# A change to a kernel

A Trainium2 kernel in raw Bass. Each change is traced through the code before it is run; then its result is given, and at the end why.

## The inputs

From the reference program:

~~~python
kernel_name = 'mk_hybrid_d1_jaxref_r8_0cd0e3'
~~~

The reference program's inputs, by name, type and shape:

~~~text
L0_attn_a_x: float32 [4, 512, 128]
L0_attn_a_proj_w: float32 [2, 128, 512]
L0_attn_a_proj_b: float32 [2, 512]
L0_attn_a_reto_w: float32 [2, 128, 128]
L0_attn_a_reto_b: float32 [2, 128]
L0_attn_a_ln1_g: float32 [2, 128]
L0_attn_a_ln1_b: float32 [2, 128]
L0_attn_a_ln2_g: float32 [2, 128]
L0_attn_a_ln2_b: float32 [2, 128]
L0_attn_a_ffn1_w: float32 [2, 128, 512]
L0_attn_a_ffn1_b: float32 [2, 512]
L0_attn_a_ffn2_w: float32 [2, 512, 128]
L0_attn_a_ffn2_b: float32 [2, 128]
L0_attn_a_lnf_g: float32 [128]
L0_attn_a_lnf_b: float32 [128]
L0_attn_b_Wq: float32 [16, 128, 8]
L0_attn_b_Wk: float32 [16, 128, 8]
L0_attn_b_Wv: float32 [16, 128, 8]
L0_attn_b_Wo: float32 [128, 128]
L0_attn_b_bo: float32 [128]
L0_ffn_gate_w: float32 [128, 8]
L0_ffn_w1: float32 [8, 128, 512]
L0_ffn_w3: float32 [8, 128, 512]
L0_ffn_w2: float32 [8, 512, 128]
~~~

## The kernel

This version passes the check below. Parts that the changes do not touch are left out, as marked.

~~~python
from contextlib import ExitStack
import numpy as np
import concourse.bass as bass
from concourse import mybir
ALU = mybir.AluOpType
ACT = mybir.ActivationFunctionType
F32 = mybir.dt.float32
BF16 = mybir.dt.bfloat16
F16 = mybir.dt.float16
I32 = mybir.dt.int32
AX_X = mybir.AxisListType.X
P = 128
D = 128
NT = 16
SEQ = 4
TPS = NT // SEQ
L = TPS * P
LAYERS = 2
H = 16
HD = D // H
# ... lines 21 to 28 left out
NP3 = 3
KQ = NP3 * NP3 * HD
# ... lines 31 to 44 left out
PICKS = 2
NTL = PICKS * NT + E - 1
# ... lines 47 to 58 left out
def constants():
# ... lines 60 to 75 left out
    c[:, C_TOK:C_TOK + NT] = FIRST + PICKS * (P * np.arange(NT)[None, :] + i[:, None])
# ... lines 77 to 90 left out
def stat_plan():
# ... lines 92 to 101 left out
    return {key: b for b, key in enumerate(plan)}
# ... lines 103 to 117 left out
def ring_plan():
# ... lines 119 to 145 left out
    return {key: k for k, key in enumerate(plan)}
# ... lines 147 to 165 left out
def pair_plan():
    plan = LEAD_USES + [use for s in range(SEQ) for v in range(NV) for use in slot_uses(s, v)] + LAST_USES
    return {key: k for k, key in enumerate(plan)}
# ... lines 169 to 174 left out
def mixer_kernel(nc, a_x, a_const, a_decay, a_proj_w, a_proj_bc, a_proj_bq, a_kv_b, a_reto_w, a_reto_b, a_lng, a_lnb,
                 a_lnf, a_ffn1_w, a_ffn1_b, a_ffn2_w, a_ffn2_b, a_wqkv, a_wo, a_bo,
                 a_gate_w, a_w1, a_w3, a_w2, a_out):
    with ExitStack() as ctx:
# ... lines 179 to 182 left out
        def sem(name):
            return ctx.enter_context(nc.semaphore(name))
# ... lines 185 to 206 left out
        w2b = tuple(w.rearrange("p (f n) -> p f n", f=FB)
                    for w in (ffn_w[:, 0, 0, :], ffn_w[:, 0, 1, :], ffn_w[:, 1, 1, :]))
        xb = proj_w[:, :, :].rearrange("p l n -> p (l n)")[:, 0:XB * XROW].rearrange(
            "p (b c) -> p b c", b=XB)
        x16 = kv_b[:, :, :].rearrange("p l n -> p (l n)")[:, 0:2 * D].bitcast(F16).rearrange(
            "p (b c) -> p b c", b=2)
        X = sb("X", [P, NT, D])
        R = sb("R", [P, NT, D])
        xn = sb("xn", [P, NT, D])
        xT = sb("xT", [P, 2, L])
        str_ = sb("str_", [P, TPS, 6])
        mvr = sb("mvr", [P, 2, TPS, 2])
        nrm = sb("nrm", [P, 2, 4, TPS])
        st6 = sb("st6", [P, 2 * TPS, 6])
        mv = sb("mv", [P, 2 * TPS, 2])
        rs = sb("rs", [P, 3, 2 * TPS])
        pm = sb("pm", [P, 4, 8 * P])
        pt = pm[:, :, :].rearrange("p b (k n) -> p b k n", k=2)
        pmf = pm[:, :, :].rearrange("p b n -> p (b n)")
        eT = pmf[:, 0:2 * F].rearrange("p (a f n) -> p a f n", a=2, f=FB)
# ... lines 227 to 234 stand in the diff
            "p (j b g a x) -> p j b g a x", j=TPS, b=2, g=2, a=NG)
        work = va[:, :, :, :].rearrange("p j a x -> p (j a x)")
        sxT = work[:, 0:2 * L].rearrange("p (a n) -> p a n", a=2)
        qgT = work[:, 2 * L:4 * L].rearrange("p (a n) -> p a n", a=2)
        vp = work[:, 4 * L:4 * L + 2 * NG * 40 * HG].rearrange("p (b a x) -> p b a x", b=2, a=NG)
        xrow1 = work[:, 4 * L:4 * L + NT * XROW].rearrange("p (t c) -> p t c", t=NT)
        ysb = work[:, 4 * L + NT * XROW:4 * L + NT * XROW + YB * D].rearrange("p (b n) -> p b n", b=YB)
        qkf = sb("qkf", [P, 2, L])
        qkt_att = R[:, 0:2 * TPS, :].rearrange("p (a i) n -> p a (i n)", a=2)
        qkp = sb("qkp", [P, NP3, 2, L], BF16)
        qst = sb("qst", [P, 2, H * L], BF16)
        kst = sb("kst", [P, 2, H * L], BF16)
        qx = kst[:, 1, :].bitcast(F32).rearrange("p (b j n) -> p b j n", b=2, j=HG)
        kf = qkp[:, :, :, :].rearrange("p i q n -> p (i q n)").bitcast(F32)[:, 0:2 * L].rearrange(
            "p (b n) -> p b n", b=2)
        hT = qst[:, 1, :].bitcast(F32).rearrange("p (a f n) -> p a f n", a=2, f=FB)
        raw = tuple(stack[:, 0, :].bitcast(F32) for stack in (qst, kst))
        stage = tuple(raw[2 * e // E][:, e % (E // 2) * 2 * F:(e % (E // 2) + 1) * 2 * F] for e in range(E))
        all_sums = wall32[:, 0:2 * F]
        xrow0 = raw[0][:, 0:NT * XROW].rearrange("p (t c) -> p t c", t=NT)
        vs = sb("vs", [P, 2, TPS * D])
        fills = vs[0:KS - KQ, 0, :]
# ... lines 257 to 271 left out
        mxT = late[0:NP3 * HG, 3 * L:3 * L + L // 2].bitcast(BF16)
        mxf = late[:, 3 * L + L // 2:3 * L + L // 2 + TPS * NP3 * HG].rearrange("p (i w) -> p i w", i=TPS)
# ... lines 274 to 277 left out
        scratch = tuple(R[:, c * TPS:(c + 1) * TPS, :].rearrange("p k n -> p (k n)") for c in (0, 2))
# ... lines 279 to 286 left out
        sl = sb("sl", [P, PICKS, TPS])
        idx = sb("idx", [P, NT, PICKS], I32)
        e2 = sb("e2", [P, 2, TPS])
        w12 = sb("w12", [P, NT, PICKS])
        slot_ = [x[:, 0:TPS * E].rearrange("p (k e) -> p k e", k=TPS) for x in scratch]
        hit_ = [x[:, TPS * E:TPS * E * (1 + PICKS)].rearrange("p (r k e) -> p r k e", r=PICKS, k=TPS)
                for x in scratch]
        tail = late[:, L:2 * L]
        after = tail[:, 0:NTL * E].rearrange("p (t e) -> p t e", e=E)
# ... lines 296 to 315 left out
        mxb = sb("mxb", [P, TPS, NP3, HG], BF16)
# ... lines 317 to 319 left out
        parts_dram = nc.dram_tensor("parts_dram", (2, 2, 5, P, L), BF16, kind="Internal").ap()
        rows_dram = nc.dram_tensor("rows_dram", (SPARE + P, XROW), F32, kind="Internal").ap()
        outs_dram = nc.dram_tensor("outs_dram", (FIRST + 2 * PICKS * ROWS, D), F32, kind="Internal").ap()
# ... lines 323 to 356 left out
        idf_sb = sem("idf_sb")
        y_out = [sem(f"y_out{b}") for b in range(YB)]
        yk_in = [sem(f"yk_in{b}") for b in range(4)]
        out_done = sem("out_done")
        filled = sem("filled")
        stack_fill = sem("stack_fill")
        parts_out = sem("parts_out")
        st_in = [[sem(f"st_in{b}_{g}") for g in range(NG)] for b in range(2)]
        st_zero = (sem("st_zeroa"), sem("st_zerob"))
        max_in = sem("max_in")
        v_chain = sem("v_chain")
        p_chain = sem("p_chain")
        xn_ready = sem("xn_ready")
        first_sb = sem("first_sb")
        stats_sb = sem("stats_sb")
        nrm_sb = sem("nrm_sb")
        xn_act = sem("xn_act")
        ring_ps = sem("ring_ps")
        ring_sb = (sem("ring_sba"), sem("ring_sbb"))
        pair_ps = sem("pair_ps")
# ... lines 377 to 382 stand in the diff
        kv_sb = sem("kv_sb")
        vp_sb = sem("vp_sb")
        kg_sb = sem("kg_sb")
        sc_ps = sem("sc_ps")
        pm_sb = sem("pm_sb")
        re_ps = sem("re_ps")
        rg_sb = sem("rg_sb")
        dst_sb = sem("dst_sb")
        state_sb = sem("state_sb")
        ro_ps = sem("ro_ps")
        ro_up = sem("ro_up")
        reto_added = sem("reto_added")
        ffn2_added = sem("ffn2_added")
        bo_added = sem("bo_added")
        shift_sb = sem("shift_sb")
        lg_d = sem("lg_d")
        routed = sem("routed")
        va_zero = sem("va_zero")
        lg_e = sem("lg_e")
        w_hi = sem("w_hi")
        w_lo = sem("w_lo")
# ... lines 404 to 408 left out
        m2_up = sem("m2_up")
# ... lines 410 to 418 left out
        A = LAYERS * SEQ
        def wait_ring(eng, *key):
            eng.wait_ge(freed(*key), RING[key] // 2 + 1)
        def freed(*key):
            return ring_sb[RING[key] % 2]
        def wait_pair(eng, *key):
            eng.wait_ge(pair_sb[PAIR[key] % 2], PAIR[key] // 2 + 1)
# ... lines 426 to 435 left out
        def wait_front(eng, what, c):
            if c >= A + 2:
                wait_pair(eng, what, c - A)
            else:
                wait_ring(eng, *front_key(what, c))
        @block.sync
        def _(sp):
            x_t = a_x.rearrange("(t p) d -> p t d", p=P)
            sp.dma_start(X[:, 0:TPS, :], x_t[:, 0:TPS, :]).then_inc(in_x[0], 16)
            sp.dma_start(lng[:, :], a_lng).then_inc(in_ret, 16)
            sp.dma_start(lnb[:, :], a_lnb).then_inc(in_ret, 16)
            sp.dma_start(proj_bc[:, :, :], a_proj_bc.rearrange("p (l c) -> p l c", l=LAYERS)).then_inc(in_ret, 16)
            sp.dma_start(proj_bq[:, :, :], a_proj_bq.rearrange("p (l j) -> p l j", l=LAYERS)).then_inc(in_ret, 16)
            sp.dma_start(proj_w[:, :, :], a_proj_w.rearrange("l d n -> d l n")).then_inc(in_ret, 16)
            sp.dma_start(kv_b[:, :, :], a_kv_b.partition_broadcast(P)).then_inc(in_ret, 16)
            for s in (2, 3):
                sp.dma_start(X[:, TPS * s:TPS * s + TPS, :], x_t[:, TPS * s:TPS * s + TPS, :]).then_inc(in_x[s], 16)
            sp.dma_start(reto_w[:, :, :], a_reto_w.rearrange("l d n -> d l n")).then_inc(in_reto, 16)
            sp.dma_start(reto_b[:, :, :], a_reto_b.partition_broadcast(P)).then_inc(in_reto, 16)
            sp.dma_start(lnf[:, :, :], a_lnf.partition_broadcast(P)).then_inc(in_ffn, 16)
            sp.dma_start(ffn1_w, a_ffn1_w.rearrange("l d n -> d l n")).then_inc(in_ffn, 16)
            sp.dma_start(ffn1_b[:, :, :], a_ffn1_b.rearrange("p (l f) -> p l f", l=LAYERS)).then_inc(in_ffn, 16)
            for layer in range(LAYERS):
                sp.dma_start(ffn2_w[:, layer, :, :],
                             a_ffn2_w[layer].rearrange("(f p) n -> p f n", p=P)).then_inc(in_ffn, 16)
            sp.dma_start(ffn2_b[:, :, :], a_ffn2_b.partition_broadcast(P)).then_inc(in_ffn, 16)
            sp.dma_start(gate_w[:, :], a_gate_w).then_inc(in_ffn, 16)
# ... lines 463 to 475 stand in the diff
                sp.dma_start(parts_dram[b, :, 2].rearrange("q p n -> p q n"), qkp[:, 2, :, :]).then_inc(parts_out, 16)
                sp.wait_ge(parts_out, 4 * 16 * (s + 1))
# ... lines 478 to 486 stand in the diff
                        for stack, which, first in ((qst, 0, 0), (kst, 1, u)):
                            part = parts_dram[b, which, first:first + NP3].rearrange("i p n -> (i p) n")
                            part = part.rearrange("(k h) n -> k (h n)", h=H)
                            sp.dma_start(stack[r, b, o], part[:, o]).then_inc(st_in[b][g], 16)
            def largest_weights():
                sp.wait_ge(w_max, E)
                sp.dma_start(amax_dram, amax[:, :]).then_inc(amax_out, 16)
                sp.wait_ge(amax_out, 16)
                sp.dma_start(all_sums.rearrange("p (r e) -> p r e", e=E),
                             amax_dram.partition_broadcast(P)).then_inc(amax_in, 16)
            def pad_rows():
                sp.wait_ge(pad_sb, 2)
                sp.dma_start(rows_dram.rearrange("(b p) c -> p b c", p=P),
                             pad[:, :].unsqueeze(1).to_broadcast([P, SPARE // P + 1, XROW])).then_inc(pad_out, 16)
            def experts(m):
                def rows_in(n):
                    k = m * NTL + n
                    if k >= XB:
                        sp.wait_ge(xt_ps, k - XB + 1)
                        sp.wait_ge(ids_sb, k - XB + 1)
                    code = sp.value_load(codes[0:1, n:n + 1], min_val=0, max_val=E * SPARE + E - 1)
                    expert = sp.snap(code % E)
                    row = sp.snap(code // E)
                    sp.dma_start(xb[:, k % XB, :], rows_dram[bass.ds(row, P), :]).then_inc(x_in[k % XB], 16)
                    return expert
                def w2_load(n, e):
                    k = m * NTL + n
                    if k >= WB2:
                        sp.wait_ge(m2_ps, k - WB2 + 1)
                    sp.dma_start(w2b[k % WB2], a_w2[bass.ds(e, 1), :, :].rearrange("a (f p) d -> p (a f) d", p=P)
                                 ).then_inc(w2_in[k % WB2], 16)
                sp.wait_ge(tables, m + 1)
                sp.wait_ge(rows_out, 16 * PICKS * NT * (m + 1))
                expert = [rows_in(n) for n in range(AHEAD)]
                for n in range(NTL):
                    w2_load(n, expert[n])
                    if (m, n) == (0, 2):
                        sp.dma_start(bo[:, :], a_bo.partition_broadcast(P)).then_inc(in_att, 16)
                    if n + AHEAD < NTL:
                        expert.append(rows_in(n + AHEAD))
                for b in range(YB):
                    sp.wait_ge(y_out[b], 16 * len(range(b, (m + 1) * NTL, YB)))
# ... lines 529 to 537 stand in the diff
            sp.wait_ge(w_lo, E)
            sp.wait_ge(sc_ps, 2 * LAST)
            sp.wait_ge(stats_sb, STAT[(LNM1, SEQ - 1)] + 1)
            sp.dma_start(wqkv, a_wqkv.rearrange("c d n -> d c n")).then_inc(in_att, 16)
            sp.dma_start(wo, a_wo).then_inc(in_att, 16)
            experts(0)
            for s in range(SEQ):
                stacks(s)
            experts(1)
            o_t = a_out.rearrange("(t p) d -> p t d", p=P)
            for s in range(SEQ):
                sp.wait_ge(m2_up, SEQ + s + 1)
                sp.dma_start(o_t[:, TPS * s:TPS * s + TPS, :], X[:, TPS * s:TPS * s + TPS, :]).then_inc(out_done, 16)
            sp.wait_ge(out_done, 16 * SEQ)
        @block.gpsimd
        def _(pool):
            nc.gpsimd.memset(vp, 0.0).then_inc(filled, 1)
            pool.wait_ge(filled, 1)
            def constant_rows():
                nc.gpsimd.memset(fills, 0.0).then_inc(filled, 1)
                pool.wait_ge(filled, 2)
                nc.gpsimd.memset(ones[0:NP3, :], 1.0).then_inc(filled, 1)
            def part_rests(s):
                pool.wait_ge(q3_sb, s)
                wait_front(pool, "k", A + s)
                nc.gpsimd.tensor_tensor(qkt_att, qkf[:, :, :], qkp[:, 0, :, :], ALU.subtract).then_inc(qt_sb, 1)
                pool.wait_ge(q2_sb, s + 1)
                nc.gpsimd.tensor_tensor(qkp[:, 2, :, :], qkt_att, qkp[:, 1, :, :], ALU.subtract).then_inc(q3_sb, 1)
            def link(ins):
                p_chain_n[0] += 1
                ins.then_inc(p_chain, 1)
                pool.wait_ge(p_chain, p_chain_n[0])
# ... lines 570 to 591 left out
            def add_reto(c):
# ... lines 593 to 596 left out
                add_bias(R, c % SEQ, reto_b[:, c // SEQ, :]).then_inc(reto_added, 1)
            def add_ffn2(c):
                pool.wait_ge(xn_act, STAT[ln_up(c)] + 1)
                add_bias(R, c % SEQ, ffn2_b[:, c // SEQ, :]).then_inc(ffn2_added, 1)
            def add_bo(s):
                pool.wait_ge(in_att, in_att_n)
                pool.wait_ge(xn_act, STAT[(LNC, s)] + 1)
                add_bias(X, s, bo[:, :]).then_inc(bo_added, 1)
# ... lines 605 to 613 left out
            def add_shift(s):
                r = slice(TPS * s, TPS * s + TPS)
                pool.wait_ge(xn_ready, s + 1)
                nc.gpsimd.tensor_tensor(X[:, r, :], X[:, r, :], lnf[:, 1, :].unsqueeze(1).to_broadcast([P, TPS, D]),
                                        ALU.add).then_inc(shift_sb, 1)
            def scatter_rows(m, s):
# ... lines 620 to 625 left out
                for k in range(TPS):
                    t = TPS * s + k
                    for r in range(PICKS):
# ... lines 629 to 692 left out
        def _(dve):
            chain = [0]
            def link(ins):
                chain[0] += 1
                ins.then_inc(v_chain, 1)
                dve.wait_ge(v_chain, chain[0])
            def bc(ap, shape, axis):
                return ap.unsqueeze(axis).to_broadcast(shape)
            def first_sums(s):
                for k in range(TPS):
                    ins = nc.vector.bn_stats(st6[:, k, :], X[:, TPS * s + k, :])
# ... lines 704 to 707 left out
            def first_factors(s):
# ... lines 709 to 720 left out
                for out, o in ((xn, TPS), (R, 0)):
                    for k in range(TPS):
                        t = TPS * s + k
                        ins = nc.vector.tensor_scalar(out[:, t, :], X[:, t, :], mv[:, k, 0:1], y[:, o + k:o + k + 1],
                                                      ALU.subtract, ALU.mult)
                ins.then_inc(xn_ready, 1)
            def inverse_deviations(tiles):
                link(nc.vector.tensor_scalar(rs[:, 0, 0:tiles], mv[:, 0:tiles, 1], EPS, None, ALU.add))
                return inverse_roots(tiles)
            def inverse_roots(tiles):
                v, y, z = (rs[:, i, 0:tiles] for i in range(3))
# ... lines 732 to 754 left out
                if b >= 1:
                    dve.wait_ge(nrm_sb, b)
                if b >= 2:
                    dve.wait_ge(xn_act, b - 1)
                v, y = (nrm[:, b % 2, k, :] for k in range(2))
                link(nc.vector.tensor_scalar(v, mvr[:, b % 2, :, 1], EPS, None, ALU.add))
                link(nc.vector.tensor_scalar(y.bitcast(I32), v.bitcast(I32), -0.5, float(0x5f3759df),
                                             ALU.mult, ALU.add))
            def better_guess(b):
                v, y, z = (nrm[:, b % 2, k, :] for k in range(3))
                link(nc.vector.tensor_tensor(z, y, y, ALU.mult))
                link(nc.vector.scalar_tensor_tensor(out=z, in0=z, scalar=-0.5, in1=v, op0=ALU.mult, op1=ALU.mult))
                link(nc.vector.scalar_tensor_tensor(out=y, in0=z, scalar=1.5, in1=y, op0=ALU.add, op1=ALU.mult))
            def factor_times_mean(b):
                y, w = nrm[:, b % 2, 1, :], nrm[:, b % 2, 3, :]
                nc.vector.scalar_tensor_tensor(out=w, in0=y, scalar=-1.0, in1=mvr[:, b % 2, :, 0], op0=ALU.mult,
                                               op1=ALU.mult).then_inc(nrm_sb, 1)
            def row_sums(src, s):
                for k in range(TPS):
                    ins = nc.vector.bn_stats(st6[:, TPS + k, :], src[:, TPS * s + k, :])
                link(ins)
# ... lines 776 to 785 stand in the diff
                link(nc.vector.tensor_scalar(amax[:, :], amax[:, :], 1e-30, None, ALU.max))
                link(nc.vector.tensor_scalar(wexp[:, :].bitcast(I32), amax[:, :].bitcast(I32), 0x7f800000, None,
                                             ALU.bitwise_and))
                nc.vector.tensor_scalar(wscale[:, :].bitcast(I32), wexp[:, :].bitcast(I32), -1.0,
                                        float(268 << 23), ALU.mult, ALU.add)
                nc.vector.tensor_scalar(winv[:, :].bitcast(I32), wexp[:, :].bitcast(I32), -float(26 << 23), None,
                                        ALU.add).then_inc(w_scaled, 1)
            def low_weight(e):
                dve.wait_ge(w_hi, e + 1)
                nc.vector.scalar_tensor_tensor(
                    out=wall[:, e, 1, :, :].rearrange("p w n -> p (w n)"), in0=stage[e],
                    scalar=wscale[:, e:e + 1], in1=wall[:, e, 0, :, :].rearrange("p w n -> p (w n)"),
                    op0=ALU.mult, op1=ALU.subtract).then_inc(w_lo, 1)
            def blocks():
                def keys_values(t):
                    dve.wait_ge(kv_ps, t + 1)
                    if t >= 2:
                        dve.wait_ge(re_ps, t - 1)
                        dve.wait_ge(kg_sb, t - 1)
                        dve.wait_ge(vp_sb, t - 1)
                    nc.vector.tensor_tensor(kvb[:, t % 2, :], PC[:, 0, 0:2 * D], kv_b[:, t // NT, :],
                                            ALU.add).then_inc(kv_sb, 1)
                def decay_q(c):
# ... lines 809 to 811 left out
                    nc.vector.tensor_tensor(
                        qgT[:, c % 2, :].rearrange("p (t n) -> p t n", t=TPS),
                        qkf[:, c % 2, :].rearrange("p (t n) -> p t n", t=TPS),
                        bc(const[:, C_GQ:C_GQ + P], [P, TPS, P], 1), ALU.mult).then_inc(qg_sb, 1)
                def decay_scores(t, u):
                    dve.wait_ge(sc_ps, 2 * t + u + 1)
                    src = PA if u == 0 else PB
                    nc.vector.tensor_tensor(pm[:, 2 * (t % 2) + u, :],
# ... lines 820 to 847 left out
                def add_out(t):
# ... lines 849 to 851 left out
                    nc.vector.tensor_tensor(R[:, r, :], PC[:, 0, 2 * D:3 * D], R[:, r, :], ALU.add).then_inc(ro_up, 1)
                def sums(t):
                    dve.wait_ge(ro_up, t + 1)
                    ins = nc.vector.bn_stats(str_[:, t % TPS, :], R[:, t % NT, :])
# ... lines 856 to 864 left out
                for t in range(LAST + 2):
# ... lines 866 to 890 left out
                    if u == 0 and 3 <= n < SEQ + 3:
                        row_sums(R, n - 3)
# ... lines 893 to 912 left out
            def add_ffn(c):
# ... lines 914 to 917 left out
                nc.vector.tensor_tensor(R[:, r, :], ring_bank[k % 2][:, :].rearrange("p (k n) -> p k n", k=TPS),
                                        R[:, r, :], ALU.add).then_inc(freed("down", c), 1)
                wait_ring(dve, "down", c)
            def leave_sums(*seqs):
                for i, s in enumerate(seqs):
                    for k in range(TPS):
                        ins = nc.vector.bn_stats(st6[:, TPS * i + k, :], R[:, TPS * s + k, :])
# ... lines 925 to 929 left out
            def leave_rows(*seqs):
                y = rs[:, 1, :]
                for i, s in enumerate(seqs):
                    for k in range(TPS):
                        t = TPS * s + k
                        ins = nc.vector.scalar_tensor_tensor(
                            out=xn[:, t, :], in0=R[:, t, :], scalar=mv[:, TPS * i + k, 0:1], in1=lnf[:, 0, :],
                            op0=ALU.subtract, op1=ALU.mult)
                link(ins)
                dve.wait_ge(shift_sb, seqs[-1] + 1)
                for i, s in enumerate(seqs):
                    for k in range(TPS):
                        t = TPS * s + k
                        ins = nc.vector.scalar_tensor_tensor(
                            out=X[:, t, :], in0=xn[:, t, :], scalar=y[:, TPS * i + k:TPS * i + k + 1],
                            in1=X[:, t, :], op0=ALU.mult, op1=ALU.add)
                link(ins)
                for i, s in enumerate(seqs):
                    for k in range(TPS):
                        ins = nc.vector.bn_stats(st6[:, TPS * i + k, :], X[:, TPS * s + k, :])
# ... lines 950 to 996 left out
            def less_largest(m, s):
# ... lines 998 to 1002 left out
                nc.vector.tensor_tensor(lgd[:, :, :] if m == 1 else all_exps[:, s, :, :], lg[:, :, :], bc(lgm[:, :], [P, TPS, E], 2),
                                        ALU.subtract).then_inc(lg_d, 1)
# ... lines 1005 to 1013 left out
            def ranks(m, s):
# ... lines 1015 to 1020 left out
                nc.vector.tensor_scalar(taken[:, c % 2, :].rearrange("p (k e) -> p k e", k=TPS), ranks_of(m, s),
                                        float(PICKS), None, ALU.is_lt).then_inc(routed, 1)
# ... lines 1023 to 1029 left out
            def all_shares():
# ... lines 1031 to 1036 left out
                link(nc.vector.reciprocal(w12[:, :, 0], total))
                nc.vector.tensor_tensor(w12[:, :, 1], w12[:, :, 0], second, ALU.mult)
            def pick_shares(m, s):
# ... lines 1040 to 1049 left out
                link(nc.vector.reciprocal(w12[:, r, 0], e2[:, 1, :]))
                nc.vector.tensor_tensor(w12[:, r, 1], w12[:, r, 0], e2[:, 0, :], ALU.mult)
            def pick_slots(m, s):
# ... lines 1053 to 1057 left out
                if s == 0:
                    link(nc.vector.tensor_copy(base[:, 0, :], const[:, C_EOFF:C_EOFF + E]))
                    nc.vector.tensor_scalar(xrow_[m][:, :, D + 1:XROW],
                                            const[:, C_TOK:C_TOK + NT].unsqueeze(2), float(m * PICKS * ROWS), None,
# ... lines 1062 to 1068 left out
                for i in range(PICKS):
# ... lines 1070 to 1075 left out
            def low_rows(m, s):
# ... lines 1077 to 1079 left out
                nc.vector.scalar_tensor_tensor(out=parts_[m][:, r, 1, :], in0=xn[:, r, :], scalar=XSCALE,
                                               in1=parts_[m][:, r, 0, :], op0=ALU.mult,
                                               op1=ALU.subtract)
            def tile_tables(m):
                if m == 1:
                    dve.wait_ge(m1_ps, NTL)
                link(nc.vector.tensor_tensor(cex, base[:, (m * SEQ + SEQ) % 2, :], const[:, C_EOFF:C_EOFF + E],
                                             ALU.subtract))
# ... lines 1088 to 1098 left out
                link(nc.vector.tensor_tensor(tb, iota, tb, ALU.subtract))
# ... lines 1100 to 1107 left out
            def experts(m):
# ... lines 1109 to 1122 left out
                        dve.wait_ge(m1_si, k - 1)
                        dve.wait_ge(m1_sb, k - 1)
                    nc.vector.tensor_copy(invb[:, k % 2:k % 2 + 1], winv[:, bass.ds(e, 1)])
                    nc.vector.tensor_copy(
                        wbuf[:, k % 2, :, :, :].rearrange("p i w n -> p (i w n)").unsqueeze(1),
                        wall[:, bass.ds(e, 1), :, :, :].rearrange("p a i w n -> p a (i w n)")).then_inc(wb_sb, 1)
                def hidden(k):
                    dve.wait_ge(m1_si, k + 1)
                    dve.wait_ge(m1_ps, k + 1)
                    if k >= 2:
                        dve.wait_ge(m2_ps, k - 1)
                    nc.vector.scalar_tensor_tensor(
                        out=eT[:, k % 2, :, :].rearrange("p f n -> p (f n)"), in0=PB[:, k % 2, :],
                        scalar=invb[:, k % 2:k % 2 + 1], in1=silu_a[:, k % 2, :], op0=ALU.mult,
                        op1=ALU.mult).then_inc(m1_sb, 1)
                def expert_out(n):
                    k = m * NTL + n
                    if k >= YB:
                        dve.wait_ge(y_out[k % YB], 16 * (k // YB))
                    dve.wait_ge(m2_ps, k + 1)
# ... lines 1143 to 1157 stand in the diff
                    if m == 0 and s < 2:
                        row_sums(X, s)
                        means(LNC, s)
                        mean_factors(STAT[(LNC, s)])
                if m == 0:
                    leave_and_route()
                    routing_tables()
                else:
                    route(m, SEQ - 1)
                    choose_slots(m, SEQ - 1)
                tile_tables(m)
                if m == 0:
                    all_shares()
                expert_weights(0, expert_of(0))
                e = expert_of(1)
                for n in range(NTL):
                    if n + 1 < NTL:
                        expert_weights(n + 1, e)
                    if n + 2 < NTL:
                        e = expert_of(n + 2)
# ... lines 1178 to 1186 left out
            def attention():
                def spread_values(s, b):
                    wait_front(dve, "v", A + s)
# ... lines 1190 to 1202 left out
                def minus_max(g):
# ... lines 1204 to 1208 left out
                    link(nc.vector.scalar_tensor_tensor(out=mxr[:, :, :], in0=rmax[:, :, :], scalar=-1.0,
                                                        in1=mxb[:, :, 0, :], op0=ALU.mult, op1=ALU.subtract))
                    link(nc.vector.tensor_copy(mxb[:, :, 1, :], mxr[:, :, :]))
                    link(nc.vector.tensor_tensor(mxb[:, :, 2, :], mxr[:, :, :], mxb[:, :, 1, :], ALU.subtract))
                    nc.vector.tensor_copy(mxf.rearrange("p i (w h) -> p i w h", w=NP3),
# ... lines 1214 to 1227 left out
                def add_out(s):
# ... lines 1229 to 1232 left out
                    nc.vector.tensor_tensor(X[:, r, :], PA[:, n % 2, :].rearrange("p (i n) -> p i n", i=TPS),
                                            X[:, r, :], ALU.add).then_inc(pair_sb[n % 2], 1)
                def out_sums(s):
                    wait_pair(dve, "wo", s)
                    row_sums(X, s)
# ... lines 1238 to 1250 left out
                for s in range(SEQ):
                    for v in range(NV):
# ... lines 1253 to 1257 left out
                        if s == 0 and v in (3, 11):
                            row_sums(X, 2 + v // GV)
# ... lines 1260 to 1300 left out
        def _(act):
            def ring(*key):
                act.wait_ge(ring_ps, RING[key] + 1)
                return ring_bank[RING[key] % 2][:, :]
            def turn(n, s, src):
                dst_ = xT[:, xt_buffer(n, s), :]
                if n in (LNM1, LNC, LNM2):
                    return nc.scalar.activation(dst_, src, ACT.Copy)
                return nc.scalar.activation(dst_, src, ACT.Identity, bias=lnb[:, n - 1:n], scale=lng[:, n - 1:n])
            def queries(c, src):
                if c >= 2:
                    act.wait_ge(sc_ps, 2 * TPS * (c - 1))
                    act.wait_ge(qg_sb, c - 1)
                for j in range(HG):
                    nc.scalar.activation(qx[:, c % 2, j, :], src, ACT.Identity, bias=proj_bq[:, c // SEQ, j:j + 1],
                                         scale=const[:, C_QM + j:C_QM + j + 1])
                return nc.scalar.activation(qkf[:, c % 2, :], src, ACT.Identity, bias=proj_bc[:, c // SEQ, 0:1])
            def keys(c, src):
                return nc.scalar.activation(kf[:, c % 2, :], src, ACT.Identity, bias=proj_bc[:, c // SEQ, 1:2])
            def first_part(s, which, src):
                if which == 0:
                    act.wait_ge(qg_sb, A)
                    if s >= 1:
                        act.wait_ge(parts_out, 4 * 16 * s)
                        act.wait_ge(qt_sb, s)
                for o in (qkf[:, which, :], qkp[:, 0, which, :]):
# ... lines 1327 to 1334 stand in the diff
                q, k = (queries, keys) if c < A else (lambda c, src: first_part(c - A, 0, src),
                                                      lambda c, src: first_part(c - A, 1, src))
                q(c, ring("q", c)).then_inc(freed("q", c), 1)
# ... lines 1338 to 1343 stand in the diff
                if s >= 2:
                    act.wait_ge(va_sb, s - 1)
                else:
                    act.wait_ge(stack_fill, 4 * 16)
                return nc.scalar.activation(vs[:, s % 2, :], src, ACT.Copy)
            def plain_turn(n, s):
                turn(n, s, ring("turn", n, s)).then_inc(freed("turn", n, s), 1)
            def logits(m, s):
                plain_turn((LNM1, LNM2)[m], s)
                keep_logits(m, s).then_inc(freed("router", m, s), 1)
            def keep_logits(m, s, src=None):
                c = m * SEQ + s
                if src is None:
                    src = ring("router", m, s)
                if c >= 1:
                    act.wait_ge(routed, c)
                return nc.scalar.activation(lg[:, :, :].rearrange("p k e -> p (k e)"), src[:, 0:TPS * E], ACT.Copy)
            def exp_all():
                act.wait_ge(lg_d, SEQ)
                e = all_exps.rearrange("p s k e -> p (s k e)")
# ... lines 1364 to 1367 left out
            def keep_counts(m, s, src=None):
# ... lines 1369 to 1372 left out
                return nc.scalar.activation(cnt_[m], src[:, 0:(TPS + 1) * E], ACT.Copy)
            def high_rows(m, s):
                r = slice(TPS * s, TPS * s + TPS)
                act.wait_ge(xn_act, STAT[((LNM1, LNM2)[m], s)] + 1)
                if m == 1:
                    act.wait_ge(rows_out, 16 * PICKS * NT)
                else:
                    act.wait_ge(w_lo, E)
                nc.scalar.activation(parts_[m][:, r, 0, :], xn[:, r, :], ACT.Copy, scale=XSCALE).then_inc(hi_sb, 1)
# ... lines 1382 to 1387 left out
            def high_weight(e):
# ... lines 1389 to 1391 left out
                nc.scalar.activation(wall[:, e, 0, :, :].rearrange("p w n -> p (w n)"), stage[e], ACT.Copy,
                                     scale=wscale[:, e:e + 1]).then_inc(w_hi, 1)
            def normalize(n, s):
                b = STAT[(n, s)]
                act.wait_ge(nrm_sb, b + 1)
                src = X if n in (LNM1, LNC, LNM2) else R
# ... lines 1398 to 1402 left out
            def first_rows(s):
                act.wait_ge(first_sb, s)
                for out, o in ((xn, TPS), (R, 0)):
                    for k in range(TPS):
                        t = TPS * s + k
                        ins = nc.scalar.activation(out[:, t, :], X[:, t, :], ACT.Identity,
# ... lines 1409 to 1458 left out
            def stack_constants(i):
                stack, fill = ((qst, zeros), (kst, ones))[i % 2]
                if i == 0:
                    act.wait_ge(filled, 3)
                    act.wait_ge(rows_out, 16 * PICKS * NT)
                    act.wait_ge(w_lo, E)
                act.dma_start(stack[KQ:KS, i // 2, :].rearrange("r (h n) -> r h n", h=H),
                              fill.unsqueeze(1).to_broadcast([KS - KQ, H, L])).then_inc(stack_fill, 16)
            def experts(m):
                def tile_turned(k):
# ... lines 1469 to 1471 left out
                    nc.scalar.activation(x16[:, k % 2, :], ring_bank[k % 2][:, 0:D].bitcast(F16),
                                         ACT.Copy).then_inc(xt_sb, 1)
# ... lines 1474 to 1489 left out
                    keep_counts(0, 2).then_inc(freed("count", 0, 2), 1)
                    normalize(LNM1, 3)
                    logits(0, 3)
                    high_rows(0, 3)
                    keep_counts(0, 3).then_inc(freed("count", 0, 3), 1)
                    exp_all()
                else:
                    normalize(LNM2, SEQ - 1)
                    logits(m, SEQ - 1)
                    exp_logits(m, SEQ - 1)
                    high_rows(m, SEQ - 1)
                    keep_counts(m, SEQ - 1).then_inc(freed("count", m, SEQ - 1), 1)
                tile_turned(m * NTL)
                for k in range(m * NTL, (m + 1) * NTL):
                    if k + 1 < (m + 1) * NTL:
                        tile_turned(k + 1)
                    gate(k)
                    if m == 0 and k % 4 == 2 and k // 4 < 4:
                        stack_constants(k // 4)
                if m == 0:
# ... lines 1510 to 1516 stand in the diff
                        what, s = use[:2]
                        if what in ("max", "tr", "wo"):
                            continue
                        n = PAIR[use]
                        act.wait_ge(pair_ps, n + 1)
                        src = PA[:, n % 2, :]
                        if what == "mx":
                            if s >= 1:
                                act.wait_ge(max_in, 16 * s)
                            ins = nc.scalar.activation(mxT, src[0:NP3 * HG, :], ACT.Copy)
                        if what == "turn":
                            ins = turn(LNC, s, src)
                        if what == "mt":
                            ins = turn(LNM2, s, src)
                        if what == "rt":
                            ins = keep_logits(1, s, src)
                        if what == "ct":
                            ins = keep_counts(1, s, src)
                        if what == "q":
                            ins = first_part(s, 0, src)
# ... lines 1537 to 1540 left out
                        if what == "ao":
                            ins = nc.scalar.activation(aoT, src, ACT.Copy)
# ... lines 1543 to 1545 left out
                def maxima(g):
# ... lines 1547 to 1549 left out
                    act.dma_start(qst[KQ:KQ + NP3, b, o:o + HG * L], mxT).then_inc(max_in, 16)
                def weighted_out(s, b):
# ... lines 1552 to 1554 left out
                    nc.scalar.activation(aor[:, b, :], (P6, P7)[b][:, :], ACT.Copy).then_inc(ao_raw, 1)
# ... lines 1556 to 1565 left out
                act.wait_ge(m2_up, SEQ)
                for s in range(SEQ):
                    for v in range(NV):
# ... lines 1569 to 1574 left out
                        if v == NV - 2 and s + 2 < SEQ:
                            second_part(s + 2)
# ... lines 1577 to 1587 left out
            act.dma_start(X[:, TPS:2 * TPS, :], x_t[:, TPS:2 * TPS, :]).then_inc(in_x[1], 16)
# ... lines 1589 to 1597 left out
        def _(pe):
            mm = nc.tensor.matmul
            def ring(*key):
                k = RING[key]
# ... lines 1602 to 1604 left out
            def pair(*key):
                n = PAIR[key]
# ... lines 1607 to 1619 left out
            def channels(c, what, bank):
                wait_front(pe, "turn", c)
                col = "qk".index(what)
                w = proj_w[:, c // SEQ, col * D:(col + 1) * D] if c < A else wqkv[:, col, :]
                return mm(bank, w, xT[:, xt_buffer(*front_key("turn", c)[1:]), :], start=True, stop=True)
            def token_values(s, bank):
                wait_front(pe, "turn", A + s)
# ... lines 1627 to 1634 left out
            def queries_keys(c):
                channels(c, "q", ring("q", c)).then_inc(ring_ps, 1)
                channels(c, "k", ring("k", c)).then_inc(ring_ps, 1)
                if c >= A:
                    token_values(c - A, ring("v", c - A)).then_inc(ring_ps, 1)
# ... lines 1640 to 1666 left out
            def blocks():
# ... lines 1668 to 1692 left out
                def retain(t):
# ... lines 1694 to 1707 left out
                    for k, a in ((k, a) for k in range(HG) for a in range(NG)):
                        h = HG * a + k
                        ins = mm(PC[32 * a:32 * a + 32, 1, 0:P], vp[:, t % 2, a, 32 * k:32 * k + 32],
                                 pm[:, 2 * (t % 2) + h // 8, (h % 8) * P:(h % 8 + 1) * P],
# ... lines 1712 to 1772 left out
            def experts(m):
# ... lines 1774 to 1782 left out
                def up(k):
                    pe.wait_ge(xt_sb, k + 1)
                    pe.wait_ge(wb_sb, k + 1)
                    for w, (bank, read, done) in enumerate(((PA, m1_si, m1a_ps), (PB, m1_sb, m1_ps))):
                        if k >= 2:
                            pe.wait_ge(read, k - 1)
                        for f in range(FB):
                            for i, (part, x) in enumerate(((0, 0), (0, 1), (1, 0))):
                                ins = mm(bank[:, k % 2, f * P:(f + 1) * P], wbuf[:, k % 2, part, w, f * P:(f + 1) * P],
# ... lines 1792 to 1822 left out
                if m == 0:
                    pe.wait_ge(in_att, in_att_n)
                    front(A)
                    front(A + 1)
            def attention():
                def head(h, c, o, n):
                    return slice(h * L + o, h * L + o + n)
                def max_scores(g, n):
# ... lines 1831 to 1833 left out
                    pe.wait_ge(st_zero[s % 2], 16 * (s // 2 + 1))
# ... lines 1835 to 1838 left out
                    mm(bank[:, 0:w], qst[0:KS, s % 2, o + i * P:o + w], kst[0:KS, s % 2, o:o + w],
                       start=False, stop=True, skip_group_check=True).then_inc(pair_ps, 1)
                def turn_max(g):
                    bank = pair("mx", g)
                    pe.wait_ge(mx_sb, g + 1)
                    for i in range(TPS):
                        ins = nc.tensor.transpose(bank[0:NP3 * HG, i * P:(i + 1) * P], mxf[:, i, :], ident)
                    ins.then_inc(pair_ps, 1)
                def exp_scores(s, v):
# ... lines 1848 to 1857 left out
                    for k in range(2):
                        o = (2 * p + k) * L + j * P
                        ins = mm(bank[:, k, 0:w], kst[0:KS, s % 2, o:o + P], qst[0:KS, s % 2, o:o + w],
# ... lines 1861 to 1898 left out
                def run(uses):
                    for what, *key in uses:
                        if what == "max":
                            max_scores(*key)
                        if what == "mx":
                            turn_max(*key)
                        if what == "tr":
                            turn_weighted(*key)
                        if what == "ao":
                            turn_out(*key)
                        if what == "wo":
                            project(*key)
                        if what == "turn":
                            turns(LNC, key[0], pair("turn", *key)).then_inc(pair_ps, 1)
                        if what == "mt":
                            turns(LNM2, key[0], pair("mt", *key)).then_inc(pair_ps, 1)
                        if what == "rt":
                            wait_pair(pe, "mt", *key)
                            router(1, key[0], pair("rt", *key)).then_inc(pair_ps, 1)
                        if what == "ct":
                            count(1, key[0], pair("ct", *key)).then_inc(pair_ps, 1)
                        if what in "qk":
                            channels(A + key[0], what, pair(what, *key)).then_inc(pair_ps, 1)
                        if what == "v":
                            token_values(key[0], pair("v", *key)).then_inc(pair_ps, 1)
                pe.wait_ge(att_const, 1)
                pe.wait_ge(stack_fill, 4 * 16)
# ... lines 1926 to 1997 left out
~~~

## The check

Each version is built for the chip and then run in the instruction-level simulator with its race detector on. The run must end, and the outputs must be finite and agree with the reference within bounds. A version can fail by a data race, a semaphore race, a deadlock, NaN or inf, wrong values, a read of memory that it has not written, or a refusal by the build. The simulator fills memory that was never written with NaN and refuses most reads of bytes that still belong to an earlier tile.

## Change 1, to the kernel above

~~~diff
--- before.py
+++ after.py
@@ -227,8 +227,8 @@
         wbuf = pmf[:, 2 * F:6 * F].bitcast(F16).rearrange("p (a i w n) -> p a i w n", a=2, i=2, w=2)
         yk = (R[:, 2 * TPS:4 * TPS, :].rearrange("p (k r) n -> p k r n", r=PICKS),
               pm[:, 3, :].rearrange("p (k r n) -> p k r n", k=TPS, r=PICKS),
-              pm[:, 1, :].rearrange("p (k r n) -> p k r n", k=TPS, r=PICKS),
-              pm[:, 2, :].rearrange("p (k r n) -> p k r n", k=TPS, r=PICKS))
+              R[:, 0:2 * TPS, :].rearrange("p (k r) n -> p k r n", r=PICKS),
+              pm[:, 1, :].rearrange("p (k r n) -> p k r n", k=TPS, r=PICKS))
         VA = 9 * HD * HG
         va = sb("va", [P, TPS, NG, VA])
         vq = va[:, :, :, :].rearrange("p j a x -> p (j a x)")[:, 0:TPS * H * 32].rearrange(
@@ -377,6 +377,9 @@
         pair_sb = (sem("pair_sba"), sem("pair_sbb"))
         qt_sb = sem("qt_sb")
         q2_sb = sem("q2_sb")
+        yk_half = sem("yk_half")
+        qt_half = sem("qt_half")
+        q2_half = sem("q2_half")
         q3_sb = sem("q3_sb")
         qg_sb = sem("qg_sb")
         kv_ps = sem("kv_ps")
@@ -463,13 +466,22 @@
             for e in range(E):
                 sp.dma_start(stage[e][:, 0:F], a_w1[e]).then_inc(stage_in[e], 16)
                 sp.dma_start(stage[e][:, F:2 * F], a_w3[e]).then_inc(stage_in[e], 16)
+            def zero_row(s):
+                b = s % 2
+                sp.dma_start(qst[KQ:KQ + NP3, b, :], qst[KQ + 8:KQ + 8 + NP3, b, :]).then_inc(st_zero[b], 16)
             def stacks(s):
                 b = s % 2
-                sp.wait_ge(q2_sb, s + 1)
+                if s == 0:
+                    zero_row(0)
+                    sp.wait_ge(q2_half, 1)
+                else:
+                    sp.wait_ge(q2_sb, s + 1)
                 if s >= 2:
                     for g in range(NG):
                         sp.wait_ge(st_in[b][g], 6 * 16 * (s // 2))
                 for first, which in ((0, 0), (0, 1), (NP3, 1)):
+                    if s == 0 and which == 1:
+                        sp.wait_ge(q2_sb, 1)
                     sp.dma_start(parts_dram[b, which, first:first + 2].rearrange("i p n -> p i n"),
                                  qkp[:, 0:2, which, :]).then_inc(parts_out, 16)
                 sp.wait_ge(q3_sb, s + 1)
@@ -478,9 +490,8 @@
                 for g in range(NG):
                     if s >= 1:
                         sp.wait_ge(ex_ps, NV * (s - 1) + GV * g + PACE)
-                    if g == 0:
-                        sp.dma_start(qst[KQ:KQ + NP3, b, :],
-                                     qst[KQ + 8:KQ + 8 + NP3, b, :]).then_inc(st_zero[b], 16)
+                    if s >= 1 and g == 0:
+                        zero_row(s)
                     o = slice(g * HG * L, (g + 1) * HG * L)
                     for u in range(NP3):
                         r = slice(NP3 * HD * u, NP3 * HD * (u + 1))
@@ -529,9 +540,16 @@
                 rows = outs_dram[FIRST + m * PICKS * ROWS:FIRST + (m + 1) * PICKS * ROWS, :].rearrange(
                     "(s k p r) n -> s p k r n", s=SEQ, k=TPS, r=PICKS)
                 for s in range(SEQ):
+                    b = s % 2 if m == 0 else s
+                    if m == 0 and s >= 2:
+                        sp.wait_ge(m2_up, s - 1)
                     if m == 1 and s == 0:
                         sp.wait_ge(m2_up, SEQ)
-                    sp.dma_start(yk[s], rows[s]).then_inc(yk_in[s], 16)
+                    if (m, s) == (0, 0):
+                        sp.dma_start(yk[b][:, 0:TPS // 2], rows[s, :, 0:TPS // 2]).then_inc(yk_half, 16)
+                        sp.dma_start(yk[b][:, TPS // 2:TPS], rows[s, :, TPS // 2:TPS]).then_inc(yk_in[b], 16)
+                    else:
+                        sp.dma_start(yk[b], rows[s]).then_inc(yk_in[b], 16)
             largest_weights()
             pad_rows()
             sp.wait_ge(w_hi, E)
@@ -776,10 +794,15 @@
             def means(n, s):
                 mean_variance(STAT[(n, s)], st6[:, TPS:2 * TPS, :])
             def first_rests():
-                wait_front(dve, "k", A)
-                nc.vector.tensor_tensor(qkt_att, qkf[:, :, :], qkp[:, 0, :, :], ALU.subtract).then_inc(qt_sb, 1)
+                for which, key, rest in ((0, "q", qt_half), (1, "k", qt_sb)):
+                    wait_front(dve, key, A)
+                    nc.vector.tensor_tensor(qkt_att[:, which, :], qkf[:, which, :], qkp[:, 0, which, :],
+                                            ALU.subtract).then_inc(rest, 1)
+                dve.wait_ge(q2_half, 1)
+                nc.vector.tensor_tensor(qkp[:, 2, 0, :], qkt_att[:, 0, :], qkp[:, 1, 0, :], ALU.subtract)
                 dve.wait_ge(q2_sb, 1)
-                nc.vector.tensor_tensor(qkp[:, 2, :, :], qkt_att, qkp[:, 1, :, :], ALU.subtract).then_inc(q3_sb, 1)
+                nc.vector.tensor_tensor(qkp[:, 2, 1, :], qkt_att[:, 1, :], qkp[:, 1, 1, :],
+                                        ALU.subtract).then_inc(q3_sb, 1)
             def weight_scales():
                 dve.wait_ge(amax_in, 16)
                 link(nc.vector.tensor_reduce(amax[:, :], all_sums.rearrange("p (r e) -> p e r", e=E), AX_X, ALU.max))
@@ -1143,15 +1166,21 @@
                     nc.vector.tensor_copy(ysb[:, k % YB, :], PC[:, k % 2, 0:D]).then_inc(y_sb, 1)
                 def combine(s):
                     c = m * SEQ + s
-                    dve.wait_ge(yk_in[s], 16 * (m + 1))
-                    for r in range(PICKS):
-                        for k in range(TPS):
-                            t = TPS * s + k
-                            ins = nc.vector.scalar_tensor_tensor(
-                                out=X[:, t, :], in0=yk[s][:, k, r, :], scalar=w12[:, t, r:r + 1],
-                                in1=X[:, t, :], op0=ALU.mult, op1=ALU.add)
-                        if r + 1 < PICKS:
-                            link(ins)
+                    b = s % 2 if m == 0 else s
+                    tiles = [range(TPS // 2), range(TPS // 2, TPS)] if c == 0 else [range(TPS)]
+                    for part in tiles:
+                        if c == 0 and part[0] == 0:
+                            dve.wait_ge(yk_half, 16)
+                        else:
+                            dve.wait_ge(yk_in[b], 16 * (s // 2 + 1 if m == 0 else (3 if s < 2 else 1)))
+                        for r in range(PICKS):
+                            for k in part:
+                                t = TPS * s + k
+                                ins = nc.vector.scalar_tensor_tensor(
+                                    out=X[:, t, :], in0=yk[b][:, k, r, :], scalar=w12[:, t, r:r + 1],
+                                    in1=X[:, t, :], op0=ALU.mult, op1=ALU.add)
+                            if r + 1 < PICKS:
+                                link(ins)
                     ins.then_inc(m2_up, 1)
                     if m == 0:
                         dve.wait_ge(m2_up, c + 1)
@@ -1327,8 +1356,14 @@
                     ins = nc.scalar.activation(o, src, ACT.Copy)
                 return ins
             def second_part(s):
-                act.wait_ge(qt_sb, s + 1)
-                nc.scalar.activation(qkp[:, 1, :, :], qkt_att, ACT.Copy).then_inc(q2_sb, 1)
+                if s == 0:
+                    act.wait_ge(qt_half, 1)
+                    nc.scalar.activation(qkp[:, 1, 0, :], qkt_att[:, 0, :], ACT.Copy).then_inc(q2_half, 1)
+                    act.wait_ge(qt_sb, 1)
+                    nc.scalar.activation(qkp[:, 1, 1, :], qkt_att[:, 1, :], ACT.Copy).then_inc(q2_sb, 1)
+                else:
+                    act.wait_ge(qt_sb, s + 1)
+                    nc.scalar.activation(qkp[:, 1, :, :], qkt_att, ACT.Copy).then_inc(q2_sb, 1)
             def turn_queries_keys(c):
                 key = front_key("turn", c)
                 turn(key[1], key[2], ring(*key)).then_inc(freed(*key), 1)
@@ -1338,6 +1373,8 @@
                 k(c, ring("k", c)).then_inc(freed("k", c), 1)
             def front(c):
                 turn_queries_keys(c)
+                if c == A:
+                    second_part(0)
                 if c >= A:
                     values(c - A, ring("v", c - A)).then_inc(freed("v", c - A), 1)
             def values(s, src):
@@ -1510,7 +1547,8 @@
                     for s in range(2):
                         normalize(LNC, s)
                         front(A + s)
-                        second_part(s)
+                        if s >= 1:
+                            second_part(s)
             def attention():
                 def run(uses):
                     for use in uses:
~~~

### Trace

1. The diff in order.
 - yk[2] moves to R[:, 0:2*TPS] and yk[3] to pm[:, 1].
 - New semaphores yk_half, qt_half and q2_half.
 - stacks: `zero_row` moves to the head of stacks(0), and the first part DMA waits q2_half.
 - The g loop: zero_row stays in place for s >= 1.
 - Gather: in m == 0 the buffers alternate, with m2_up waits; the first load is halved.
 - first_rests is split into q and k.
 - combine takes the same buffers and counts.
 - second_part(0) is split.
 - front(A) calls second_part(0) before values.
 - The loop at the end of ACT's experts(0) skips second_part for s = 0.

2. yk shapes. TPS = 4 and PICKS = 2, so one buffer holds 4*2*128 = 1024 fp32. R[:, 0:8, :] gives 8*128 = 1024 and pm[:, 1] gives 8*128 = 1024. Both reshape as named.

3. Does yk[2] collide with qkt_att, also R[:, 0:2*TPS]? In m = 0, b is 0,1,0,1, so that block is not loaded. In m = 1 it is loaded after every y_out wait of experts(1), long after the q3_sb of the last stacks, which SP itself awaited (`sp.wait_ge(q3_sb, s + 1)`), so the last reads of qkt_att are over. The scratch use of R in choose_slots(1, 3) precedes tile_tables(1), and SP waited `tables`. yk[3] at pm[:, 1] was a gather target in m = 1 before as yk[2], after the experts' weight buffer had been read. These close.

4. Gather counts. m = 0: yk_half 16; yk_in[0] reaches 16 at s = 0 and 32 at s = 2; yk_in[1] reaches 16 at s = 1 and 32 at s = 3. m = 1: yk_in[0] and yk_in[1] reach 48, yk_in[2] and yk_in[3] reach 16. The waits are 16*(s//2+1), then 48 for s < 2 and 16 otherwise. They match.
 Can two loads fill one count? The s = 2 load is issued after m2_up >= 1, and combine(0) waited yk_in[0] >= 16 first, so no. Reuse of yk[0] at s = 2 follows m2_up >= 1, whose increment is on combine(0)'s last instruction on strict-FIFO VectorE. The two halves have separate semaphores. Closed.

5. combine for c = 0: part 0 does k = 0,1 for r = 0, links, then r = 1; part 1 does k = 2,3 likewise. The link separates the two updates of each X tile, and `ins` at the end is the last update of tile 3. Sums are unchanged.

6. first_rests. DVE waits q, writes qkt_att[:, 0], increments qt_half; waits k, writes qkt_att[:, 1], increments qt_sb. ACT reads half 0 after qt_half, increments q2_half, reads half 1 after qt_sb, increments q2_sb. DVE reads each half after q2_half or q2_sb, which also carries its own earlier write back to it, as the Trainium skill on VectorE asks for a same-engine read after a write. q3_sb sits on the later instruction. For s = 1, part_rests waits q3_sb >= 1 before rewriting qkt_att. Data ordering closes.

7. Cycle? ACT does q(A), k(A), then second_part(0), which needs only DVE's first_rests. first_rests needs q and k from ACT. values(0) now follows. A DVE wait on values(0) ahead of first_rests would close a cycle; the call site of first_rests is in lines left out. Nothing printed shows such an order, and the printed use of "v" is spread_values in attention. SP's m2_up waits need combine(0) and combine(1), whose gathers were issued earlier. No printed cycle.

8. parts_out: three DMAs plus one give 64 per s. The first, `(0, 0)`, reads qkp[:, 0:2, 0], written by ACT before q2_half; `(0, 1)` and `(NP3, 1)` follow q2_sb >= 1. Closed.

9. zero_row(0): `sp.dma_start(qst[KQ:KQ + NP3, b, :], qst[KQ + 8:KQ + 8 + NP3, b, :])` with b = 0. Who writes the source? stack_constants(0) on ACT: `act.dma_start(stack[KQ:KS, i // 2, :]...)` with i = 0, so qst[KQ:KS, 0], incrementing stack_fill by 16. It writes both the source rows and the destination rows KQ..KQ+2. Does SP order itself after that completion?
 The old position came after `sp.wait_ge(q2_sb, 1)`. There, second_part(0) ran after front(A), whose values(0) performs `act.wait_ge(stack_fill, 4 * 16)`; thus q2_sb implied all four fills had landed.

10. The new position is the first line of stacks(0), before any wait there. SP's nearest preceding waits are those of experts(0): tables, rows_out, xt_ps, ids_sb, m2_ps, y_out, then `sp.wait_ge(m2_up, s - 1)` giving 1 and 2. Do any of them carry stack_fill?
 ACT issues the fills at k = 2, 6, 10, 14 and goes on with gate(k) without waiting. xt, gate and m2 progress therefore shows at most that the fill was issued. combine(0) and combine(1) wait yk_half and yk_in, loaded by SP after y_out. The printed waits on stack_fill are ACT's in values and PE's at the start of attention, both later than this point: values(0) follows normalize(LNC, 0) and front(A), and SP awaits neither.
 Even the q2_half wait would not carry it now, since second_part(0) has moved ahead of values.

11. Could queue order save it? The fill is issued from ACT, zero_row from SP. The Trainium skill on DMA says that DMAs through the same engine, let alone across engines, are not ordered, and that only the completion semaphore orders a dependent one. The fill was issued many expert tiles earlier and has probably landed in time, so values would come out right; but no semaphore path exists on the printed lines. This is an unordered read after write on qst[KQ+8:KQ+11, 0] and an unordered double write on qst[KQ:KQ+3, 0].

12. For s >= 1 zero_row follows q2_sb, and ACT passed values(0) earlier, so those are ordered. For b = 0 the later maxima writes wait PE's st_zero chain. Left-out lines in DVE or the y_out issuer could in principle wait stack_fill, but none printed does.

13. Weighing: gather reuse, counts and split remainders hold. The fault met first is zero_row(0) against stack_constants(0): two DMAs on different queues over the same SBUF rows with the ordering wait lost by moving both zero_row and second_part ahead of values. The forecast is a data race reported by the detector.

Verdict before the run: it fails with a data race (chance of passing: 17 in 100).

### Result

The version failed with a data race.

~~~text
RaceCondition: Single-core race (core 0)
READ(qst) without proper synchronization with prior op WRITE(qst) that updates stack_fill to 16, but this READ only waited on stack_fill >= 0. Both are SDMA packets (numbered per (queue, engine) ring, over the whole run, in the order their producers registered them): prior is packets on HWDGE queue of Activation (qActDynamicHW) engines 0,1,2,3,4,5,6,7,8,9,10,11 (#3 on engine 0); current is packets on HWDGE queue of SP (qSPDynamicHW) engines 0,1,2 (#123 on engine 0): different DMA queues, and nothing but a waited semaphore orders packets across queues. Remedy: wait the earlier DMA's semaphore b [cut]
Prior Instruction I-9598 : ACT DMACopy wait:S[w_lo]>=8 out=[dt.bfloat16@qst_set+1179648:[[16384, 24], [512, 16], [1, 512]]] in=[dt.bfloat16@vs_set:[[2048, 24], [0, 16], [1, 512]]] queue=qActDynamicHW mode=Copy oob_is_err=True cce_op=AluOpType.bypass single_packet=False ant_dge_precooked=False  update:S[stack_fill]+=16
Current Instruction I-1108 :  SP DMACopy out=[dt.bfloat16@qst_set+1179648:[[16384, 3], [1, 8192]]] in=[dt.bfloat16@qst_set+1310720:[[16384, 3], [1, 8192]]] queue=qSPDynamicHW mode=Copy oob_is_err=True cce_op=AluOpType.bypass single_packet=False ant_dge_precooked=False  update:S[st_zeroa]+=16
~~~

## Trying a fix

Steps 9 to 11 found this: I-9598 is `stack_constants(0)`, raising `stack_fill` to 16; I-1108 is the early `zero_row(0)`, with 0 waited. SP needs the full 64 there, since the four fills share one semaphore and a partial count identifies no fill. The message's remedy is cut.

~~~diff
--- before.py
+++ after.py
@@ -473,4 +473,5 @@
                 b = s % 2
                 if s == 0:
+                    sp.wait_ge(stack_fill, 4 * 16)
                     zero_row(0)
                     sp.wait_ge(q2_half, 1)
~~~

The full count orders both the source read and the destination write of `zero_row(0)` after the fill. ACT issues all four fills inside experts(0), before `front(A)`, without waiting for `stacks(0)`, so the wait closes no printed cycle. Later calls follow `q2_sb`, after `values(0)`. The risk is a second fault hidden by the first, in the split remainders, the moved gather buffers or the left-out call of `first_rests`; the printed counts agree, so passing is likely. Chance of passing: 85 in 100.

The patched version passed the check.

The run confirms that the full `stack_fill` wait orders the early `zero_row(0)`, and that the rest of the change passes with it; the patched version was not run on a chip. The patch cures the fault. It gives up the freedom of that copy, and of what SP issues behind it, to start before all four fills have landed; the part DMAs of `stacks(0)` already stood behind that point before the change. No other printed place needs the wait, since `zero_row` for s >= 1 follows `q2_sb`.

## Why change 1 failed

The rule, in the check's message and in the Trainium skill's page on DMA, is that only a waited completion semaphore orders DMAs on different queues. Before the change, SP's wait on `q2_sb` gave that order indirectly, because `second_part(0)` ran after `values(0)` and its wait for all the fills.

A chip has no ordering here either: the copy could read stale rows, or the fill could land over the copied rows. The fill is issued many expert tiles earlier, so actual damage is unlikely; not run.

The trace in hindsight. The forecast was right. Steps 9 to 11 decided it, and they hold but for one placement in step 10: `values(0)` does not follow `front(A)`, it is the last call inside it. Nothing turns on that, since SP awaits neither. Step 7 left the place where `first_rests` is called open, and step 12 left open whether unseen lines wait `stack_fill`. The message settles the latter for this copy, since it finds no count of that semaphore waited. The patched version settles step 7 for the simulator: it adds only this wait and ends without a deadlock. The unordered double write on the destination rows, in step 11, is not named by the message; it is a second conflict of the same pair by the printed lines, and the same wait orders it.

To carry over. When a DMA is moved ahead of a wait, or the instruction that raises the awaited semaphore is moved earlier on its engine, list every completion that wait carried indirectly, fills from another queue included, and check that each one a moved access needs is still awaited before it, directly or through another wait.
